# A change to a kernel

A Trainium2 kernel in raw Bass. Each change is traced through the code before it is run; then its result is given, and at the end why.

## The inputs

From the reference program:

~~~python
kernel_name = 'mk_recurrent_d4_jaxref_r8_f28c00'
~~~

The reference program's inputs, by name, type and shape:

~~~text
L0_attn_x: float32 [16, 512, 128]
L0_attn_Wq: float32 [128, 128]
L0_attn_Wk: float32 [128, 128]
L0_attn_Wv: float32 [128, 128]
L0_attn_Wo: float32 [128, 128]
L0_ffn_expert_embeddings: float32 [8, 128]
L0_ffn_first_linear: float32 [8, 256, 128]
L0_ffn_second_linear: float32 [8, 128, 256]
L1_attn_Mq: float32 [128, 512]
L1_attn_Mk: float32 [128, 512]
L1_attn_Mv: float32 [128, 128]
L1_ffn_wqkv: float32 [2, 128, 1536]
L1_ffn_q_scale: float32 [2, 64]
L1_ffn_k_scale: float32 [2, 64]
L1_ffn_wo: float32 [2, 512, 128]
L1_ffn_ln_g: float32 [2, 128]
L1_ffn_ln_b: float32 [2, 128]
L1_ffn_w1: float32 [2, 128, 682]
L1_ffn_b1: float32 [2, 682]
L1_ffn_w2: float32 [2, 341, 128]
L1_ffn_b2: float32 [2, 128]
L2_attn_Wqkv: float32 [384, 128]
L2_attn_bqkv: float32 [384]
L2_attn_Wpre: float32 [16, 16]
L2_attn_Wpost: float32 [16, 16]
L2_attn_Wout: float32 [128, 128]
L2_attn_bout: float32 [128]
L2_ffn_Wg: float32 [8, 128]
L2_ffn_bg: float32 [8]
L2_ffn_W1: float32 [8, 64, 128]
L2_ffn_W2: float32 [8, 128, 64]
L3_attn_W: float32 [128, 384]
L3_ffn_wg_red: float32 [16, 128]
L3_ffn_wg: float32 [8, 16]
L3_ffn_w1: float32 [8, 128, 512]
L3_ffn_b1: float32 [8, 512]
L3_ffn_w2: float32 [8, 512, 128]
L3_ffn_b2: float32 [8, 128]
~~~

## The kernel

This version passes the check below. Parts that the changes do not touch are left out, as marked.

~~~python
import math
from contextlib import ExitStack
import numpy as np
import concourse.bass as bass
from concourse import mybir
F32 = mybir.dt.float32
BF16 = mybir.dt.bfloat16
ALU = mybir.AluOpType
ACT = mybir.ActivationFunctionType
AX = mybir.AxisListType
P = 128
D = 128
T = 512
# ... lines 14 to 21 left out
        self.eng, self.sem, self.n = eng, sem, 0
# ... lines 23 to 31 left out
        def sb(name, shape, dt=F32):
            return ctx.enter_context(nc.sbuf_tensor(f"{tag}_{name}", shape, dt))
        def sem(name):
            return nc.alloc_semaphore(f"{tag}_{name}")
# ... lines 36 to 90 left out
        self.loop, self.at = loop, at
# ... lines 92 to 114 left out
    ident, w1, w2, expert = ahead.take("ident w1 w2 expert")
# ... lines 116 to 118 left out
def paired_attention_weights(nc, ctx, dram):
    S, W = 8, 64
    ahead = Ahead(nc, ctx, "a1", {"ident": [P, P], "wq": [D, S, 2, W], "wk": [D, 2, 2, 2, W], "wv": [D, D]})
    ident, wq, wk, wv = ahead.take("ident wq wk wv")
# ... lines 123 to 127 left out
def streamed_transformer_weights(nc, ctx, dram):
    H, W, L = 8, 64, 2
    ahead = Ahead(nc, ctx, "f1", {
        "ident": [P, P], "mask": [P, 2, P], "shift": [P, 2, P], "rotary": [P, 4, NC, W], "scale": [P, 2, L, W],
        "w_qkv": [D, L, 3 * H * W], "ln_g": [D, L], "ln_b": [D, L],
        "b1": [P, L, 2, 3], "b2": [P, L, D]})
    ident, mask, shift, rotary, scale = ahead.take("ident mask shift rotary scale")
    w_qkv, ln_g, ln_b, b1, b2 = ahead.take("w_qkv ln_g ln_b b1 b2")
    ahead.loads = [(ident[:], dram["ident"]), (w_qkv[:, 0], dram["L1_wqkv"][0]),
                   (rotary[:], dram["L1_rotary"]), (scale[:, 0], dram["L1_q_scale"].partition_broadcast(P)),
                   (scale[:, 1], dram["L1_k_scale"].partition_broadcast(P)), (mask[:], dram["L1_window_mask"]),
# ... lines 139 to 147 left out
    ident, w_in, w_out, pre, post = ahead.take("ident w_in w_out pre post")
# ... lines 149 to 164 left out
    place, home, before, steps, tile_no = ahead.take("place home before steps tile_no")
# ... lines 166 to 173 left out
        def sb(name):
            return ctx.enter_context(nc.sbuf_tensor(f"{tag}_{name}", [P, NC, D], F32))
        def sem(name):
            return nc.alloc_semaphore(f"{tag}_{name}")
# ... lines 178 to 216 left out
def paired_attention_phase(nc, tag, before_dram, x_dram, s_dram, routes, batches, ahead, following):
    G, S, W = 8, 8, 64
# ... lines 219 to 224 left out
    with nc.cleanup_on_exit(), ExitStack() as ctx:
        def sb(name, shape, dt=F32):
            return ctx.enter_context(nc.sbuf_tensor(f"{tag}_{name}", shape, dt))
        def sem(name):
            return nc.alloc_semaphore(f"{tag}_{name}")
# ... lines 230 to 235 left out
        ident, wq, wk, wv = ahead.take("ident wq wk wv")
# ... lines 237 to 241 left out
        neg_max = sb("neg_max", [P, 2, 2])
# ... lines 243 to 254 left out
        scores_ready, max_ready, probs_ready = sem("scores_ready"), sem("max_ready"), sem("probs_ready")
# ... lines 256 to 319 left out
        def _(act):
# ... lines 321 to 325 left out
            def keep_q(b, buf, s, bank):
                act.wait_ge(q_projected, b.of(S, s + 1))
                act.activation(q[:, buf, :, s, :], grouped(bank), ACT.Copy,
                               scale=1.0 / math.sqrt(W)).then_inc(q_ready, 1)
            def exps(j, s):
                rho, g = divmod(s, G)
                act.wait_ge(max_ready, j.of(STEPS, s + 1))
# ... lines 333 to 335 left out
                for r in range(2):
                    last = act.activation(probs[:, rho, r, g].rearrange("p s t -> p (s t)"),
                                          scores_ps[s % 2][:, r, :], ACT.Exp, bias=neg_max[:, s % 2, r:r + 1],
# ... lines 339 to 362 left out
        def _(dve):
# ... lines 364 to 367 left out
            def col_max(j, s):
                dve.wait_ge(scores_ready, j.of(STEPS, s + 1))
                dve.tensor_reduce(neg_max[:, s % 2], scores_ps[s % 2][:], AX.X, ALU.max,
                                  negate=True).then_inc(max_ready, 1)
# ... lines 372 to 375 left out
            def keep_k(b, buf, m, bank):
                rho, a = divmod(m, 2)
                dve.wait_ge(k_projected, b.of(4, m + 1))
                dve.tensor_copy(k[:, buf, rho, :, a, :], grouped(bank)).then_inc(k_ready, 1)
            def keep_v(b, buf, n):
                dve.wait_ge(v_projected, b.of(1, 1))
                for half in range(2):
                    lo = half * W
                    src = misc[n][lo:lo + W, :].rearrange("p (g r two d) -> p r g two d", g=4, r=S // 2, two=2)
                    dve.tensor_copy(v[lo:lo + W, buf, :, n * 4:n * 4 + 4, 0:DV],
# ... lines 386 to 451 left out
        def _(pe):
# ... lines 453 to 467 left out
            def products(b, buf, rho, part):
# ... lines 469 to 478 left out
                for m in range(4):
                    s = 4 * four + m
                    last = pe.matmul(out_ps[four][32 * m:32 * m + 32, :], v[:, buf, 2 * rho + r, s, :],
# ... lines 482 to 554 left out
def streamed_transformer_phase(nc, dram, tag, x_dram, s_dram, out_dram, batches, ahead, following):
    L, H, W = 2, 8, 64
    HP = H // 2
# ... lines 558 to 568 left out
    with nc.cleanup_on_exit(), ExitStack() as ctx:
        def sb(name, shape, dt=F32):
            return ctx.enter_context(nc.sbuf_tensor(f"{tag}_{name}", shape, dt))
        def sem(name):
            return nc.alloc_semaphore(f"{tag}_{name}")
# ... lines 574 to 580 left out
        ident, mask, shift, rotary, scale = ahead.take("ident mask shift rotary scale")
# ... lines 582 to 584 left out
        ident16, mask16 = sb("ident16", [P, P], BF16), sb("mask16", [P, 2, P], BF16)
# ... lines 586 to 597 left out
        row_max, neg_max = sb("row_max", [P, 2, HP]), sb("neg_max", [P, 2, HP])
# ... lines 599 to 613 left out
        ffn_weights, tables, pads = sem("ffn_weights"), sem("tables"), sem("pads")
# ... lines 615 to 621 left out
        scores_ready, max_ready, probs_ready = sem("scores_ready"), sem("max_ready"), sem("probs_ready")
# ... lines 623 to 788 left out
        def _(act):
# ... lines 790 to 795 left out
            def exps(b, item, c, hh):
                act.wait_ge(max_ready, b.of(2 * NC, unit(c, hh) + 1))
                if item >= 1 or c >= 1:
                    act.wait_ge(probs_turned, b.of(2 * NC, unit(c, hh) - 1))
                for hp in range(HP):
                    h = 2 * hp + hh
                    last = act.activation(probs[:, hh, hp, :], score_ps[hh][:, hp * P:(hp + 1) * P], ACT.Exp,
                                          bias=neg_max[:, hh, hp:hp + 1], scale=q_norms[:, item % 2, c, h:h + 1])
# ... lines 804 to 882 left out
        def _(dve):
# ... lines 884 to 904 left out
            dve.tensor_copy(ident16[:], ident[:]).then_inc(tables, 1)
            dve.tensor_copy(mask16[:], mask[:]).then_inc(tables, 1)
            def sum_squares(b, item, c, kind):
# ... lines 908 to 910 left out
                dve.tensor_reduce(sums[:, kind, :], heads(squares[:, kind, :]), AX.X, ALU.add).then_inc(sums_ready, 1)
# ... lines 912 to 926 left out
            def unit_max(b, item, c, hh):
                dve.wait_ge(scores_ready, b.of(2 * NC, 2 * c + hh + 1))
                chain(dve.tensor_reduce(row_max[:, hh, :], score_ps[hh][:].rearrange("p (h k) -> p h k", h=HP), AX.X,
                                        ALU.max, negate=True))
# ... lines 931 to 935 left out
                dve.tensor_tensor(neg_max[:, hh, :], row_max[:, hh, :], norms, ALU.mult).then_inc(max_ready, 1)
# ... lines 937 to 1037 left out
        def _(pe):
# ... lines 1039 to 1098 left out
            def scores(b, item, c):
# ... lines 1100 to 1103 left out
                for hh in range(2):
                    pe.matmul(score_ps[hh][:].rearrange("p (h k) -> p h k", h=HP), ident16[:],
                              mask16[:, min(c, 1):min(c, 1) + 1, :].to_broadcast([P, HP, P]), start=True, stop=False)
# ... lines 1107 to 1194 left out
            def body(j, n):
                for c in range(STEPS):
# ... lines 1197 to 1201 left out
                    if n == 0 and c == 2:
                        pe.wait_ge(tables, 2)
# ... lines 1204 to 1245 left out
class RoutedRows:
    E, I, K = 8, 512, 4
    WIDE, X, S, HOME, HALF = 3 * D + 2, slice(D + 2, 2 * D + 2), slice(2 * D + 2, 3 * D + 2), D, D + 1
# ... lines 1249 to 1251 left out
        def sb(name, shape, dt=F32):
            return ctx.enter_context(nc.sbuf_tensor(f"routed_{name}", shape, dt))
        E, I, K = self.E, self.I, self.K
# ... lines 1255 to 1258 left out
        self.ident = sb("ident", [P, P])
# ... lines 1260 to 1268 left out
def routed_experts_phase(nc, tag, routed_rows, out_dram, batches):
    E, I, K = routed_rows.E, routed_rows.I, routed_rows.K
# ... lines 1271 to 1274 left out
    with nc.cleanup_on_exit(), ExitStack() as ctx:
        def sb(name, shape, dt=F32):
            return ctx.enter_context(nc.sbuf_tensor(f"{tag}_{name}", shape, dt))
        def sem(name):
            return nc.alloc_semaphore(f"{tag}_{name}")
        def ps(name):
            return ctx.enter_context(nc.psum_tensor(f"{tag}_{name}_ps", [P, 512], F32))
        WIDE, X, S, HOME, HALF = (routed_rows.WIDE, routed_rows.X, routed_rows.S, routed_rows.HOME, routed_rows.HALF)
        out_flat = out_dram.rearrange("b t d -> (b t) d")
        ident, w1, w2, b1, b2 = routed_rows.ident, routed_rows.w1, routed_rows.w2, routed_rows.b1, routed_rows.b2
# ... lines 1285 to 1364 left out
        def _(dve):
# ... lines 1366 to 1383 left out
            def add_x(g):
                if g >= 4:
                    dve.wait_ge(y_scattered[g % 4], 16 * GROUP * (g // 4))
                dve.tensor_tensor(y_tiles[:, g % 4], scaled[:, g % 2], x_tiles[:, g % RING, :, X], ALU.add).then_inc(y_kept, 1)
# ... lines 1388 to 1432 left out
def upper_attention_phase(nc, dram, tag, x_dram, routed_rows, batches, ahead):
    ORDER = (0, 3, 1, 2)
# ... lines 1435 to 1438 left out
    X, S, HOME, HALF = routed_rows.X, routed_rows.S, routed_rows.HOME, routed_rows.HALF
# ... lines 1440 to 1449 left out
    with nc.cleanup_on_exit(), ExitStack() as ctx:
        def sb(name, shape, dt=F32):
            return ctx.enter_context(nc.sbuf_tensor(f"{tag}_{name}", shape, dt))
        def sem(name):
            return nc.alloc_semaphore(f"{tag}_{name}")
# ... lines 1455 to 1461 left out
        place, home, before, steps, tile_no = ahead.take("place home before steps tile_no")
# ... lines 1463 to 1472 left out
        slot = sb("slot", [P, batches * NC], mybir.dt.int32)
# ... lines 1474 to 1478 left out
        ident, ones = routed_rows.ident, sb("ones", [P, P])
# ... lines 1480 to 1484 left out
        masked = sb("masked", [P, 2, T])
        masked_score = sb("masked_score", [P, 1])
        neg_max = sb("neg_max", [P, 2])
# ... lines 1488 to 1500 left out
        max_ready, probs_ready, probs_turned = sem("max_ready"), sem("probs_ready"), sem("probs_turned")
# ... lines 1502 to 1528 left out
        def _(sp):
            def load_x(b):
                sp.dma_start(rows[:, b, :, X], x_rows[b]).then_inc(x_loaded[b], 16)
# ... lines 1532 to 1547 left out
        def _(pool):
# ... lines 1549 to 1557 left out
            def normalise(b):
# ... lines 1559 to 1562 left out
                pool.tensor_tensor(xn, rows[:, b.at, :, X], moments[:, :, 0:1].to_broadcast([P, NC, D]),
# ... lines 1564 to 1573 left out
            def scatter(b, c):
# ... lines 1575 to 1582 left out
                pool.indirect_dma_start(routed_rows.x, bass.IndirectOffsetOnAxis(ap=slot[:, row:row + 1], axis=0),
# ... lines 1584 to 1609 left out
        def _(act):
# ... lines 1611 to 1639 left out
            def exps(b, n, k):
                c = ORDER[k]
                act.wait_ge(max_ready, b.of(NC, k + 1))
                if c:
                    if n >= 1:
                        act.wait_ge(summed_ready, b.of(NC, k + 1 - NC))
                    act.activation(masked_prob[:, k:k + 1], masked_score[:], ACT.Exp, bias=neg_max[:, k % 2:k % 2 + 1],
# ... lines 1647 to 1649 left out
                act.activation(probs[:, k, 0:width(c)], masked[:, k % 2, 0:width(c)], ACT.Exp,
                               bias=neg_max[:, k % 2:k % 2 + 1], scale=1.0).then_inc(probs_ready, 1)
# ... lines 1652 to 1680 left out
        def _(dve):
# ... lines 1682 to 1689 left out
            dve.tensor_reduce(wg_norm[:], wg_sq[:], AX.X, ALU.add).then_inc(gate_weights, 1)
            def moments_of(b):
                dve.wait_ge(x_loaded[b], 16)
                for c in range(NC):
                    last = dve.bn_stats(stats[:, c, :], rows[:, b, c, X])
# ... lines 1695 to 1707 left out
            def route(g, i):
# ... lines 1709 to 1719 left out
                if i == 0:
                    op = dve.tensor_reduce(top[:, 0:N], x, AX.X, ALU.max)
# ... lines 1722 to 1727 left out
                if i == 4:
                    op = dve.tensor_reduce(top_rank[:, 0:N], eq[:, 0:N], AX.X, ALU.max)
# ... lines 1730 to 1732 left out
                if i == 6:
                    dve.wait_ge(exp_ready, g + 1)
                    op = dve.tensor_reduce(weight[:, 0:N], diff[:, 0:N], AX.X, ALU.add)
# ... lines 1736 to 1760 left out
                if i == 18:
                    op = dve.tensor_reduce(slot_sum[:, 0:N], taken[:, :, 0:N].rearrange("p e n -> p n e"), AX.X, ALU.add)
                if i == 19:
                    op = dve.tensor_copy(slot[:, r0:r1], slot_sum[:, 0:N])
# ... lines 1765 to 1778 left out
            def mask_scores(b, n, k):
                c = ORDER[k]
                dve.wait_ge(scores_ready, b.of(NC, k + 1))
                chain(dve.scalar_tensor_tensor(hit[:, 0:width(c)], score_ps[k % 2][:, 0:width(c)], 0.0,
                                               below[:, 0:width(c)], ALU.is_equal, ALU.max))
                if n >= 1 or k >= 2:
                    dve.wait_ge(probs_ready, b.of(NC, k - 1))
                dve.scalar_tensor_tensor(masked[:, k % 2, 0:width(c)], hit[:, 0:width(c)], MASKED,
                                         score_ps[k % 2][:, 0:width(c)], ALU.mult, ALU.add).then_inc(masked_ready, 1)
            def row_max(b, n, k):
                c = ORDER[k]
                dve.wait_ge(masked_ready, b.of(NC, k + 1))
                dve.tensor_reduce(neg_max[:, k % 2:k % 2 + 1], masked[:, k % 2, 0:width(c)], AX.X, ALU.max,
                                  negate=True).then_inc(max_ready, 1)
            def add_earlier(b, n, k):
                c, slot = ORDER[k], k % 2
# ... lines 1795 to 1797 left out
                if c == 0:
                    dve.tensor_copy(summed[:, slot, :], out_ps[slot][:, 0:VW]).then_inc(summed_ready, 1)
                else:
                    dve.wait_ge(earlier_kept, b.of(1, 1))
                    dve.scalar_tensor_tensor(summed[:, slot, :], earlier[:, n % 2, c - 1, :], masked_prob[:, k:k + 1],
                                             out_ps[slot][:, 0:VW], ALU.mult, ALU.add).then_inc(summed_ready, 1)
                dve.wait_ge(summed_ready, b.of(NC, k + 1))
                dve.reciprocal(inv_sum[:, slot:slot + 1], summed[:, slot, D:VW]).then_inc(inv_ready, 1)
# ... lines 1806 to 1816 left out
            def body(j, n):
                chain.restart()
                for k in range(STEPS):
# ... lines 1820 to 1822 left out
                    if exists(n + o1):
                        mask_scores(j.plus(o1), n + o1, k1)
# ... lines 1825 to 1835 left out
            chain(dve.tensor_reduce(tiles_of[:], over[:], AX.X, ALU.add))
# ... lines 1837 to 1841 left out
            dve.tensor_reduce(expert[:], past[:], AX.X, ALU.add)
# ... lines 1843 to 1845 left out
            chain(dve.tensor_reduce(tile_at[:], skipped[:], AX.X, ALU.add))
# ... lines 1847 to 1973 left out
def chunked_lora_phase(nc, dram, tag, x_dram, s_dram, out_dram, batches, following):
# ... lines 1975 to 1978 left out
    with nc.cleanup_on_exit(), ExitStack() as ctx:
        def sb(name, shape, dt=F32):
            return ctx.enter_context(nc.sbuf_tensor(f"{tag}_{name}", shape, dt))
        def sem(name):
            return nc.alloc_semaphore(f"{tag}_{name}")
# ... lines 1984 to 1987 left out
        ident = sb("ident", [P, P])
# ... lines 1989 to 2006 left out
        weights = sem("weights")
# ... lines 2008 to 2024 left out
        def _(sp):
            rows.load(sp, 0, 0)
            sp.dma_start(*loads[0]).then_inc(weights, 16)
            sp.wait_ge(rows.x_loaded, 16)
            for dst, src in loads[2::2]:
                sp.dma_start(dst, src).then_inc(weights, 16)
# ... lines 2031 to 2080 left out
        def _(act):
            act.wait_ge(rows.x_loaded, 16)
            for dst, src in loads[1::2]:
                act.dma_start(dst, src).then_inc(weights, 16)
# ... lines 2085 to 2122 left out
        def _(dve):
# ... lines 2124 to 2126 left out
            dve.wait_ge(weights, 16 * len(loads))
            def wide(a):
                return a.unsqueeze(2).to_broadcast([P, NC, E])
            def one_hot(dst, top_value):
                chain(dve.tensor_reduce(top_value[:], logits[:], AX.X, ALU.max))
                chain(dve.tensor_tensor(eq[:], logits[:], wide(top_value[:]), ALU.is_equal))
                chain(dve.tensor_tensor(eq[:], eq[:], rank[:], ALU.mult))
                chain(dve.tensor_reduce(top_rank[:], eq[:], AX.X, ALU.max))
# ... lines 2135 to 2141 left out
            def route_second():
                chain(dve.scalar_tensor_tensor(logits[:], first[:], -3.0e38, logits[:], ALU.mult, ALU.add))
# ... lines 2144 to 2183 left out
        def _(pe):
            pe.wait_ge(weights, 16 * len(loads))
# ... lines 2186 to 2234 left out
class Routes:
    CAPACITY = NB * T // 8
    GROUPS = 16
    DUMP = 16 * T
    WIDE = D + 4
    GATES, FIRST, HOME = D, D + 2, D + 3
    def __init__(self, nc, batches):
        def dram(name, shape, dt=F32):
            return nc.dram_tensor(f"routes_{name}", shape, dt, kind="Internal").ap()
        self.x_sorted = dram("x_sorted", ((self.GROUPS + 1 + 2 * batches) * T, self.WIDE))
        self.y_rows = dram("y_rows", (2 * NB * T + self.GROUPS * T, D))
        self.x_groups = self.x_sorted.rearrange("(g t p) d -> g p t d", t=NC, p=P)
        self.y_batches = self.y_rows.rearrange("(k b c p) d -> k b p c d", b=NB, c=NC, p=P)
def causal_attention_phase(nc, dram, tag, x_dram, s_dram, routes, batches, following):
    H, DH = 16, 8
    STEPS = 32
    NG = 16
    NPT = 4
    PV_LAG = 3
    E = 8
    GROUPS = ((0, 8), (8, 14), (14, 16)) if batches == 16 else ((0, batches),)
    COUNT = 8
    PICK_OPS, WEIGH_OPS, PLACE_OPS = 12, 6, 15
    ALL_OPS = PICK_OPS + WEIGH_OPS + PLACE_OPS
    MOST = max(NC * (last - first) for first, last in GROUPS)
    def group_at(n):
        for g, (first, last) in enumerate(GROUPS):
            if last - 3 == n:
                return g
        return None
    def place(s):
        tp, rest = divmod(s, 8)
        c, rp = divmod(rest, 2)
        return tp // 2, tp % 2, c, rp
    def place_first(s):
        t, p, c, rp = place(s)
        return t, p, NC - 1 - c, 1 - rp
    with nc.cleanup_on_exit(), ExitStack() as ctx:
        def sb(name, shape, dt=F32):
            return ctx.enter_context(nc.sbuf_tensor(f"{tag}_{name}", shape, dt))
        def sem(name):
            return nc.alloc_semaphore(f"{tag}_{name}")
        def ps(name, banks=1):
            shape = [P, 512] if banks == 1 else [P, banks, 512]
# ... lines 2279 to 2287 stand in the diff
        q = sb("q", [P, 2, T])
        q_less = sb("q_less", [P, 2, T])
        k = sb("k", [P, 2, 2, 2, T])
        v = sb("v", [P, 2, NC, H, 32])
        xn = sb("xn_all", [P, batches, NC, routes.WIDE])
        zeros = sb("zeros", [P, NC, D])
        w_gate = sb("w_gate", [D, E])
        rank = sb("rank", [P, E])
        below, ones = sb("below", [P, P]), sb("ones", [P, P])
        place_of, place_full, dump = sb("place_of", [P, E]), sb("place_full", [P, E]), sb("dump", [P, 1])
        logits, eq = sb("logits", [P, batches * NC, E]), sb("eq", [P, MOST, E])
        both, picks = sb("both", [P, 2, MOST, E]), sb("picks", [P, E, MOST])
        top, top2, second_rank = sb("top", [P, MOST]), sb("top2", [P, MOST]), sb("second_rank", [P, MOST])
        diff, weight = sb("diff", [P, MOST]), sb("weight", [P, 2, MOST])
        counts = sb("counts", [P, 2, E * MOST])
        start, at, fits = sb("start", [P, E * MOST]), sb("at", [P, E, MOST]), sb("fits", [P, E, MOST])
        carry, base = sb("carry", [P, E]), sb("base", [P, E])
        taken = sb("taken", [P, 2, MOST, E])
        taken_sum, aside = sb("taken_sum", [P, 2, MOST]), sb("aside", [P, 2, MOST])
        spare = sb("spare", [P, 2, batches * NC])
        home = sb("home", [P, batches * NC])
        to_rows = sb("to_rows", [P, 2, batches * NC], mybir.dt.int32)
        neg_max = sb("neg_max", [P, 2, NC, P])
        probsT = sb("probsT", [P, NPT, 4, T])
        outT = sb("outT", [P, 2, 4, T])
        inv_sum = sb("inv_sum", [P, H])
        o = sb("o", [P, NC, D])
        oT = sb("oT", [D, T])
        s_out = sb("s_out", [P, NC, D])
# ... lines 2317 to 2323 stand in the diff
        max_placed, q_less_ready = sem("max_placed"), sem("q_less_ready")
        scores_ready, max_ready = sem("scores_ready"), sem("max_ready")
        scoresT_ready, probsT_ready = sem("scoresT_ready"), sem("probsT_ready")
        select_begun, past_kept = sem("select_begun"), sem("past_kept")
        products_done = sem("products_done")
        outT_kept = sem("outT_kept")
        outT_kept_act = sem("outT_kept_act")
        out_turned, o_taken = sem("out_turned"), sem("o_taken")
        o_turned, oT_ready = sem("o_turned"), sem("oT_ready")
        y_ready, s_ready = sem("y_ready"), sem("s_ready")
        s_stored, s_free = sem("s_stored"), sem("s_free")
        zeros_ready, zeroed = sem("zeros_ready"), sem("zeroed")
        logits_done, logits_kept = sem("logits_done"), sem("logits_kept")
        diff_ready, exp_ready, picks_ready = sem("diff_ready"), sem("exp_ready"), sem("picks_ready")
        counted = sem("counted")
        slots_ready, scatter_begun, scattered = sem("slots_ready"), sem("scatter_begun"), sem("scattered")
        filled = sem("filled")
        dve_chain, route_chain = sem("dve_chain"), sem("route_chain")
        loads = [(ident[:], dram["ident"]), (mask[:], dram["causal"]), (w_q[:], dram["L0_wq"]),
                 (w_k[:], dram["L0_wk"]), (w_v[:], dram["L0_wv"]), (w_out[:], dram["L0_WoT"]),
                 (one_row[:], dram["L0_one_row"]), (parity[:], dram["L0_parity"]),
                 (w_gate[:], dram["L0_w_gate"]), (rank[:], dram["L3f_rank"]), (below[:], dram["L3f_below"]),
                 (place_of[:], dram["L0f_place_of"]), (place_full[:], dram["L0f_place_full"]), (dump[:], dram["L0f_dump"]),
                 (spare[:], dram["L0f_spare"][:, :, 0:batches * NC]),
                 (home[:], dram["L0f_home"][:, 0:batches * NC])]
        fill_groups = dram["L0f_fill"].rearrange("(g t p) d -> g p t d", t=NC, p=P)
        s_rows = s_dram.rearrange("b (c p) d -> b p c d", p=P)
        LAST = batches - 1
        def bodies(eng, body):
            for n in range(-1, batches + 1):
                body(Count(None, n), n)
        def has_scores(n):
            return n <= LAST - 1
        def has_scoresT(n):
            return 0 <= n <= LAST
        def pair_of(n, u):
            return (n % 2 + u) % 3
        block = ctx.enter_context(nc.Block())
        @block.sync
        def _(sp):
            rows.load(sp, 0, 0)
            sp.dma_start(*loads[0]).then_inc(weights, 16)
            sp.wait_ge(rows.x_loaded, 16)
            for dst, src in loads[2::2]:
                sp.dma_start(dst, src).then_inc(weights, 16)
# ... lines 2369 to 2395 left out
        def _(pool):
# ... lines 2397 to 2415 left out
            def keep_past(j, n, s):
                t, p, c, rp = place(s)
                pool.wait_ge(probsT_ready, j.of(STEPS, s + 1))
                pool.sem_inc(select_begun, 1)
                diagonal = probsT[:, (s // 2) % NPT, 2 * rp:2 * rp + 2, 0:P]
# ... lines 2421 to 2432 left out
        def _(act):
            act.wait_ge(rows.x_loaded, 16)
            for dst, src in loads[1::2]:
                act.dma_start(dst, src).then_inc(weights, 16)
            act.wait_ge(weights, 16 * len(loads))
# ... lines 2438 to 2440 left out
            def keep_k(b, buf, t):
                act.wait_ge(k_projected, b.of(2, t + 1))
                for p in range(2):
                    act.activation(k[:, buf, t, p, :], misc[:], ACT.Identity, scale=parity[:, p:p + 1],
                                   bias=one_row[:, p:p + 1]).then_inc(k_ready, 1)
            def exps(j, n, s):
                t, p, c, rp = place(s)
# ... lines 2448 to 2451 left out
                slot = ring[pair_of(n, 2 * s + 1)]
                act.activation(probsT[:, g % NPT, 2 * rp:2 * rp + 2, 0:m], slot[:, :, 0:m],
# ... lines 2454 to 2495 left out
        def _(dve):
# ... lines 2497 to 2514 left out
            def route(g, i):
# ... lines 2516 to 2527 left out
                if i == 0:
                    op = dve.tensor_reduce(top[:, 0:N], x, AX.X, ALU.max)
# ... lines 2530 to 2533 left out
                if i in (3, 9):
                    op = dve.tensor_reduce(top_rank, eq[:, 0:N], AX.X, ALU.max)
                if i == 4:
                    op = dve.tensor_tensor(best, eq[:, 0:N], per_row(top_rank), ALU.is_equal)
                if i == 5:
                    op = dve.scalar_tensor_tensor(x, best, -3.0e38, x, ALU.mult, ALU.add)
                if i == 6:
                    op = dve.tensor_reduce(top2[:, 0:N], x, AX.X, ALU.max)
# ... lines 2542 to 2574 left out
                if i == 23:
                    op = dve.tensor_tensor(carry[:], starts[:, :, N - 1],
                                           totals.rearrange("p (e n) -> p e n", e=E)[:, :, N - 1], ALU.add)
                if i == 24:
                    op = dve.tensor_tensor(starts, starts,
                                           counts[:, 0, 0:E * N].rearrange("p (e n) -> p e n", e=E), ALU.add)
                if i == 25:
                    op = dve.tensor_tensor(at[:, :, 0:N], starts, per_expert(place_of[:]), ALU.add)
                if i == 26:
                    op = dve.tensor_tensor(fits[:, :, 0:N], at[:, :, 0:N], per_expert(place_full[:]), ALU.is_lt)
                if i == 27:
                    op = dve.tensor_tensor(at[:, :, 0:N], at[:, :, 0:N], fits[:, :, 0:N], ALU.mult)
                if i in (28, 29):
                    op = dve.tensor_tensor(taken[:, i - 28, 0:N], both[:, i - 28, 0:N], by_row, ALU.mult)
                if i == 30:
                    op = dve.tensor_reduce(taken_sum[:, :, 0:N], taken[:, :, 0:N], AX.X, ALU.add)
                if i == 31:
                    op = dve.scalar_tensor_tensor(aside[:, :, 0:N], taken_sum[:, :, 0:N], 0.0, spare[:, :, r0:r1],
                                                  ALU.is_ge, ALU.mult)
                if i == 32:
                    op = dve.scalar_tensor_tensor(to_rows[:, :, r0:r1], taken_sum[:, :, 0:N], dump[:, 0:1],
                                                  aside[:, :, 0:N], ALU.add, ALU.add)
                op.then_inc(route_chain, 1)
            def route_step(n, s):
                g = group_at(n)
                if g is not None and 26 <= s:
                    route(g, 2 * (s - 26))
                    route(g, 2 * (s - 26) + 1)
                    if s == 31:
                        dve.wait_ge(route_chain, g * ALL_OPS + PICK_OPS)
                        dve.sem_inc(diff_ready, 1)
                g = group_at(n - 1)
                if g is not None:
                    if 2 <= s < 2 + WEIGH_OPS:
                        route(g, PICK_OPS + s - 2)
                    if s == 2 + WEIGH_OPS:
                        dve.wait_ge(route_chain, g * ALL_OPS + PICK_OPS + WEIGH_OPS)
                        dve.sem_inc(picks_ready, 1)
                    if COUNT < s <= COUNT + PLACE_OPS:
                        route(g, s - COUNT - 1 + PICK_OPS + WEIGH_OPS)
                    if s == COUNT + PLACE_OPS + 1:
                        dve.wait_ge(route_chain, (g + 1) * ALL_OPS)
                        dve.sem_inc(slots_ready, 1)
            rows.moments_of(dve, chain, 0)
# ... lines 2619 to 2626 stand in the diff
            chain(dve.memset(v[:], 0.0))
            chain(dve.memset(v[:, :, :, :, DH:DH + 1], 1.0))
            keep_logits(Count(None, 0))
            def row_max(j, n, s):
                t, p, c, rp = place_first(s)
                m = (c + 1) * P
# ... lines 2633 to 2640 stand in the diff
            def take_chunk(b, c):
                dve.wait_ge(out_turned, b.of(NC, c + 1))
                heads = misc[:].rearrange("p (h d) -> p h d", h=H)
                chain(dve.reciprocal(inv_sum[:].unsqueeze(2), heads[:, :, DH:DH + 1]))
                dve.tensor_tensor(o[:, c, :].rearrange("p (h d) -> p h d", h=H), heads[:, :, 0:DH],
                                  inv_sum[:].unsqueeze(2).to_broadcast([P, H, DH]), ALU.mult).then_inc(o_taken, 1)
            def keep_outT(b, buf, tp):
                dve.wait_ge(products_done, b.of(NG, NPT + 4 * tp + 4))
                dve.tensor_copy(outT[:, buf, tp, :], acc[:]).then_inc(outT_kept, 1)
            def body(j, n):
                if n >= 0:
                    chain.restart()
                for s in range(STEPS):
                    if n <= LAST - 1:
                        row_max(j, n, s)
                    if 0 <= n <= LAST and s == 2:
                        less_max(j, 1)
                    if n >= 1 and s == PV_LAG:
                        keep_outT(j.plus(-1), (n - 1) % 2, 3)
                    if 0 <= n <= LAST and s == 16 + PV_LAG:
                        if n >= 2:
                            dve.wait_ge(out_turned, j.of(NC, -4))
                        keep_outT(j, n % 2, 1)
                    if n <= LAST - 1 and s == 10:
                        dve.wait_ge(v_projected, j.of(1, 2))
                        dve.tensor_copy(v[:, (n + 1) % 2, :, :, 0:DH],
                                        misc[:].rearrange("p (c h d) -> p c h d", c=NC, h=H)).then_inc(v_ready, 1)
                    if n <= LAST - 2:
                        if s == 5:
                            rows.moments_of(dve, chain, j.plus(2).number())
                        if s == 9:
                            normalise(j.plus(2))
                        if s == 25:
                            keep_logits(j.plus(2))
                        if s == 12:
                            dve.wait_ge(rows.xn_turned, j.of(1, 3))
                            dve.tensor_copy(rows.xT[:], misc[:]).then_inc(rows.xT_ready, 1)
                    route_step(n, s)
                    if n <= LAST - 1 and s == 18:
                        less_max(j.plus(1), 0)
                    if n >= 1 and s in (14, 16, 26, 28):
                        take_chunk(j.plus(-1), (14, 16, 26, 28).index(s))
            bodies(dve, body)
        @block.tensor
        def _(pe):
            pe.wait_ge(weights, 16 * len(loads))
            pe.sem_inc(products_done, NPT)
            def project_q(b, t):
                pe.matmul(misc[:], w_q[:, t, :], rows.xT[:], start=True, stop=True).then_inc(q_projected, 1)
            def project_k(b, t):
                pe.matmul(misc[:], w_k[:, t, :], rows.xT[:], start=True, stop=True).then_inc(k_projected, 1)
            def pair_free(j, n, u):
                for back in range(2):
                    for w in range(u - 1 if back == 0 else 2 * STEPS - 1, -1, -1):
                        step, transposed = divmod(w, 2)
                        if pair_of(n - back, w) != pair_of(n, u):
                            continue
                        if transposed and has_scoresT(n - back):
                            pe.wait_ge(probsT_ready, j.plus(-back).of(STEPS, step + 1))
                            return
# ... lines 2701 to 2711 stand in the diff
                b, buf = j.plus(1), (n + 1) % 2
                if s % 16 == 0:
                    pe.wait_ge(q_ready, b.of(2, t + 1))
                if s % 8 == 0:
                    pe.wait_ge(k_ready, b.of(4, 2 * t + p + 1))
# ... lines 2717 to 2724 stand in the diff
                if s % 16 == 0:
                    pe.wait_ge(q_less_ready, j.of(2, t + 1))
                slot = ring[pair_of(n, 2 * s + 1)]
                m = T - c * P
                for a in range(2):
                    r = 32 * (2 * rp + a)
                    last = pe.matmul(slot[:, a, 0:m], k[r:r + 32, n % 2, t, p, c * P:(c + 1) * P],
                                     q_less[r:r + 32, t, c * P:T], start=True, stop=True)
                last.then_inc(scoresT_ready, 1)
            def products(b, buf, g):
                tp, c = divmod(g, NC)
                pe.wait_ge(past_kept, b.of(STEPS, 2 * g + 2))
                if g == 0:
                    pe.wait_ge(v_ready, b.of(1, 1))
                if c == 0:
                    if tp % 2 == 0:
                        pe.wait_ge(outT_kept, b.of(2, tp // 2 + 1))
                    else:
                        pe.wait_ge(outT_kept_act, b.of(2, tp // 2 + 1))
                for r in range(4):
                    last = pe.matmul(acc[32 * r:32 * r + 32, c * P:T], v[:, buf, c, 4 * tp + r, :],
                                     probsT[:, g % NPT, r, 0:T - c * P], start=(c == 0), stop=(c == NC - 1),
                                     skip_group_check=True)
                last.then_inc(products_done, 1)
            def place_max(b, t):
                pe.wait_ge(max_ready, b.of(STEPS, 16 * t + 16))
                for c in range(NC):
                    last = pe.transpose(misc[:, c * P:(c + 1) * P], neg_max[:, t, c, :], ident[:])
                last.then_inc(max_placed, 1)
            def turn_rows(b):
                pe.wait_ge(rows.xn_ready, b.of(NC, NC))
                for c in range(NC):
                    last = pe.transpose(misc[:, c * P:(c + 1) * P], xn[:, b.at, c, 0:D], ident[:])
                last.then_inc(rows.xn_turned, 1)
            def route(b):
                for c in range(NC):
                    last = pe.matmul(misc[:, c * E:(c + 1) * E], rows.xT[:, c * P:(c + 1) * P], w_gate[:], start=True,
                                     stop=True)
                last.then_inc(logits_done, 1)
            def count(g):
                N = NC * (GROUPS[g][1] - GROUPS[g][0])
                pe.wait_ge(picks_ready, g + 1)
                pe.matmul(misc[:, 0:E * N].rearrange("p (e n) -> p e n", e=E), below[:], picks[:, :, 0:N], start=True,
                          stop=True)
                pe.matmul(misc[:, E * N:2 * E * N].rearrange("p (e n) -> p e n", e=E), ones[:], picks[:, :, 0:N],
                          start=True, stop=True).then_inc(counted, 1)
            def body(j, n):
                if n >= 2:
                    pe.wait_ge(s_ready, j.of(1, -1))
# ... lines 2774 to 2781 stand in the diff
                        scoresT(j, n, s)
                    g, odd = divmod(s - 1 - PV_LAG, 2)
                    if odd == 0:
                        if g >= 0 and 0 <= n <= LAST:
                            products(j, n % 2, g)
                        if g < 0 and n >= 1:
                            products(j.plus(-1), (n - 1) % 2, g + NG)
                    if 0 <= n <= LAST and s == 2:
                        if n < 2:
                            pe.wait_ge(k_ready, j.of(4, 6))
                            pe.wait_ge(logits_kept, j.of(1, 2))
                        place_max(j, 1)
                    if s == COUNT and group_at(n - 1) is not None:
                        if n <= LAST - 1:
                            pe.wait_ge(k_ready, j.of(4, 8))
                        count(group_at(n - 1))
                    if n <= LAST - 1:
                        if s == 4:
                            if n >= 0:
                                pe.wait_ge(q_less_ready, j.of(2, 2))
                            else:
                                pe.wait_ge(logits_kept, 1)
                            project_q(j.plus(1), 1)
                        if s == 6:
                            pe.wait_ge(q_ready, j.of(2, 4))
                            project_k(j.plus(1), 1)
                        if s == 10:
                            if group_at(n - 1) is not None:
                                pe.wait_ge(route_chain, group_at(n - 1) * ALL_OPS + PICK_OPS + WEIGH_OPS + 1)
                            else:
                                pe.wait_ge(k_ready, j.of(4, 8))
                            for c in range(NC):
                                last = pe.matmul(misc[:, c * D:(c + 1) * D], rows.xT[:, c * P:(c + 1) * P], w_v[:],
                                                 start=True, stop=True)
                            last.then_inc(v_projected, 1)
                    if n <= LAST - 2 and s == 12:
                        pe.wait_ge(v_ready, j.of(1, 2))
                        turn_rows(j.plus(2))
                    if n >= 1 and s in (14, 16, 26, 28):
                        c = (14, 16, 26, 28).index(s)
                        if c == 0:
                            pe.wait_ge(outT_kept, j.of(2, 1))
                            if n <= LAST - 2:
# ... lines 2825 to 2830 left out
                            pe.wait_ge(o_taken, j.of(NC, c - NC))
                        if c == 2:
                            if n <= LAST - 2:
                                pe.wait_ge(logits_kept, j.of(1, 3))
                            elif n <= LAST - 1:
                                pe.wait_ge(q_less_ready, j.of(2, 3))
                            else:
                                pe.wait_ge(o_taken, j.of(NC, c - NC))
                        for tp in range(4):
                            last = pe.transpose(misc[:, tp * P:(tp + 1) * P],
                                                outT[:, (n - 1) % 2, tp, c * P:(c + 1) * P], ident[:])
                        last.then_inc(out_turned, 1)
                    if n <= LAST - 1 and s == 18:
                        if n >= 1:
                            pe.wait_ge(o_taken, j.of(NC, 2 - NC))
                        elif n <= LAST - 2:
                            pe.wait_ge(rows.xT_ready, j.of(1, 3))
                        place_max(j.plus(1), 0)
                    if n <= LAST - 2:
                        if s == 20:
                            pe.wait_ge(q_less_ready, j.of(2, 3))
                            project_q(j.plus(2), 0)
                        if s == 22:
                            pe.wait_ge(q_ready, j.of(2, 5))
                            project_k(j.plus(2), 0)
                        if s == 24:
                            pe.wait_ge(k_ready, j.of(4, 10))
                            route(j.plus(2))
                    if n >= 1 and s == 29:
                        pe.wait_ge(o_taken, j.of(NC, 0))
                        for c in range(NC):
                            last = pe.transpose(misc[:, c * P:(c + 1) * P], o[:, c, :], ident[:])
                        last.then_inc(o_turned, 1)
                    if n >= 1 and s == 31:
                        pe.wait_ge(oT_ready, j.of(1, 0))
                        for c in range(NC):
                            last = pe.matmul(misc[:, c * D:(c + 1) * D], oT[:, c * P:(c + 1) * P], w_out[:],
                                             start=True, stop=True)
                        last.then_inc(y_ready, 1)
            turn_rows(Count(None, 0))
            pe.wait_ge(rows.xT_ready, 1)
            first = Count(None, 0)
            project_q(first, 0)
            pe.wait_ge(q_ready, 1)
# ... lines 2875 to 2881 stand in the diff
    GROUPS = 16
    PER = GROUPS // E
    with nc.cleanup_on_exit(), ExitStack() as ctx:
        def sb(name, shape, dt=F32):
            return ctx.enter_context(nc.sbuf_tensor(f"{tag}_{name}", shape, dt))
        def sem(name):
            return nc.alloc_semaphore(f"{tag}_{name}")
        def ps(name):
            return ctx.enter_context(nc.psum_tensor(f"{tag}_{name}_ps", [P, 512], F32))
        ident, w1, w2, expert = ahead.take("ident w1 w2 expert")
        x = sb("x", [P, GROUPS, NC, routes.WIDE])
        xT = sb("xT", [D, 2, T])
        hidden = sb("hidden", [P, 2, K, T])
        y_tiles = sb("y_tiles", [P, GROUPS, NC, D])
        other, gate1, gate2 = (sb(name, [P, GROUPS * NC]) for name in ("other", "gate1", "gate2"))
        homes = sb("homes", [P, GROUPS * NC], mybir.dt.int32)
        turn_ps = [ps("turn0"), ps("turn1")]
        hidden_ps = [ps(f"hidden{n}") for n in range(4)]
        y_ps = [ps("y0"), ps("y1")]
        tables = sem("tables")
        loaded = [sem(f"loaded{g}") for g in range(GROUPS)]
        homes_ready, rows_scattered = sem("homes_ready"), sem("rows_scattered")
        turned, xT_kept = sem("turned"), sem("xT_kept")
        first_done, second_done = sem("first_done"), sem("second_done")
        first_ready, second_ready = sem("first_ready"), sem("second_ready")
        y_done, y_kept = sem("y_done"), sem("y_kept")
        dve_chain = sem("dve_chain")
        block = ctx.enter_context(nc.Block())
        @block.sync
        def _(sp):
            for g in range(4):
                sp.dma_start(x[:, g], routes.x_groups[g]).then_inc(loaded[g], 16)
            sp.wait_ge(loaded[3], 16)
            for g in range(4, GROUPS):
                sp.dma_start(x[:, g], routes.x_groups[g]).then_inc(loaded[g], 16)
            for n in range(len(following.loads)):
                following.load(sp, n)
            following.all_loaded(sp)
            sp.wait_ge(rows_scattered, 16 * GROUPS * NC)
        @block.gpsimd
        def _(pool):
            for g in range(GROUPS):
                pool.wait_ge(homes_ready, 1 if g < 4 else 2)
                pool.wait_ge(y_kept, g + 1)
# ... lines 2926 to 3015 left out
def mixed_attention_phase(nc, tag, x_dram, s_dram, batches, ahead):
# ... lines 3017 to 3023 left out
    NS, NPR, NT = 4, 4, 2
    with nc.cleanup_on_exit(), ExitStack() as ctx:
        def sb(name, shape, dt=F32):
            return ctx.enter_context(nc.sbuf_tensor(f"{tag}_{name}", shape, dt))
        def sem(name):
            return nc.alloc_semaphore(f"{tag}_{name}")
# ... lines 3030 to 3032 left out
        ident, w_in, w_out, pre, post = ahead.take("ident w_in w_out pre post")
# ... lines 3034 to 3042 left out
        neg_max = sb("neg_max", [P, NS])
# ... lines 3044 to 3055 left out
        scores_ready, max_ready, probs_ready = sem("scores_ready"), sem("max_ready"), sem("probs_ready")
# ... lines 3057 to 3147 left out
        def _(act):
            def exps(b, n, first):
                act.wait_ge(max_ready, b * U + (n + 1))
                if not first or n >= NPR:
                    act.wait_ge(probs_turned, b * U + (n - NPR + 1))
                act.activation(probs[:, n % NPR, :], scores_ps[n % NS][:], ACT.Exp, bias=neg_max[:, n % NS:n % NS + 1],
# ... lines 3154 to 3191 left out
        def _(dve):
# ... lines 3193 to 3218 left out
            def row_max(b, n, first):
# ... lines 3220 to 3222 left out
                dve.tensor_reduce(neg_max[:, n % NS:n % NS + 1], scores_ps[n % NS][:], AX.X, ALU.max,
                                  negate=True).then_inc(max_ready, 1)
# ... lines 3225 to 3360 left out
def constants():
# ... lines 3362 to 3385 left out
    slot = np.arange(Routes.DUMP)
    fill = np.zeros((Routes.DUMP, Routes.WIDE), np.float32)
    fill[:, Routes.FIRST], fill[:, Routes.HOME] = 8 - slot // Routes.CAPACITY, 2 * NB * T + slot
# ... lines 3389 to 3494 left out
~~~

## The check

Each version is built for the chip and then run in the instruction-level simulator with its race detector on. The run must end, and the outputs must be finite and agree with the reference within bounds. A version can fail by a data race, a semaphore race, a deadlock, NaN or inf, wrong values, a read of memory that it has not written, or a refusal by the build. The simulator fills memory that was never written with NaN and refuses most reads of bytes that still belong to an earlier tile.

## Change 1, to the kernel above

~~~diff
--- before.py
+++ after.py
@@ -2279,9 +2279,8 @@
             return ctx.enter_context(nc.psum_tensor(f"{tag}_{name}_ps", shape, F32))
         rows = Rows(nc, ctx, tag, x_dram)
         ident = sb("ident", [P, P])
-        ident16 = sb("ident16", [P, P], BF16)
         mask = sb("mask", [P, P])
-        mask16 = sb("mask16", [P, P], BF16)
+        mask_row = sb("mask_row", [P, T], BF16)
         w_q, w_k = sb("w_q", [D, 2, P]), sb("w_k", [D, 2, P])
         w_v, w_out = sb("w_v", [D, D]), sb("w_out", [D, D])
         one_row, parity = sb("one_row", [P, 2]), sb("parity", [P, 2])
@@ -2317,7 +2316,7 @@
         ring = [ps(f"pair{n}", 2) for n in range(3)]
         acc = ps("acc")
         misc = ps("misc")
-        weights, tables = sem("weights"), sem("tables")
+        weights = sem("weights")
         q_projected, q_ready = sem("q_projected"), sem("q_ready")
         k_projected, k_ready = sem("k_projected"), sem("k_ready")
         v_projected, v_ready = sem("v_projected"), sem("v_ready")
@@ -2619,8 +2618,8 @@
             dve.memset(neg_max[:], 0.0)
             normalise(Count(None, 0))
             dve.wait_ge(weights, 16 * len(loads))
-            dve.tensor_copy(ident16[:], ident[:])
-            dve.tensor_copy(mask16[:], mask[:]).then_inc(tables, 1)
+            dve.memset(mask_row[:, 0:T - P], 0.0)
+            chain(dve.tensor_copy(mask_row[:, T - P:T], mask[:]))
             dve.tensor_copy(xn[:, :, :, routes.HOME], home[:].rearrange("p (b c) -> p b c", c=NC))
             dve.wait_ge(rows.xn_turned, 1)
             dve.tensor_copy(rows.xT[:], misc[:]).then_inc(rows.xT_ready, 1)
@@ -2633,8 +2632,11 @@
                 b = j.plus(1)
                 dve.wait_ge(scores_ready, b.of(STEPS, s + 1))
                 at = 64 * rp + 16 * p + DH
-                dve.tensor_reduce(neg_max[:, t, c, at:at + 33:32], ring[pair_of(n, 2 * s)][:, :, 0:m], AX.X, ALU.max,
-                                  negate=True).then_inc(max_ready, 1)
+                slot = ring[pair_of(n, 2 * s)]
+                for a in range(2):
+                    last = dve.tensor_tensor_reduce(slot[:, a, 0:m], slot[:, a, 0:m], mask_row[:, T - m:T], -1.0, 3.0e38,
+                                                    ALU.add, ALU.min, neg_max[:, t, c, at + 32 * a:at + 32 * a + 1])
+                last.then_inc(max_ready, 1)
             def less_max(b, t):
                 dve.wait_ge(max_placed, b.of(2, t + 1))
                 dve.tensor_tensor(q_less[:, t, :], q[:, t, :], misc[:], ALU.add).then_inc(q_less_ready, 1)
@@ -2701,11 +2703,6 @@
                         if not transposed and n - back >= -1 and has_scores(n - back):
                             pe.wait_ge(max_ready, j.plus(1 - back).of(STEPS, step + 1))
                             return
-            def mask_scores(j, n, s):
-                t, p, c, rp = place_first(s)
-                for a in range(2):
-                    pe.matmul(ring[pair_of(n, 2 * s)][:, a, c * P:(c + 1) * P], ident16[:], mask16[:], start=True,
-                              stop=False, skip_group_check=True)
             def scores(j, n, s):
                 t, p, c, rp = place_first(s)
                 slot = ring[pair_of(n, 2 * s)]
@@ -2717,8 +2714,7 @@
                 for a in range(2):
                     r = 32 * (2 * rp + a)
                     last = pe.matmul(slot[:, a, 0:(c + 1) * P], q[r:r + 32, t, c * P:(c + 1) * P],
-                                     k[r:r + 32, buf, t, p, 0:(c + 1) * P], start=False, stop=True,
-                                     skip_group_check=True)
+                                     k[r:r + 32, buf, t, p, 0:(c + 1) * P], start=True, stop=True)
                 last.then_inc(scores_ready, 1)
             def scoresT(j, n, s):
                 t, p, c, rp = place(s)
@@ -2774,8 +2770,6 @@
                 for s in range(STEPS):
                     if has_scores(n):
                         pair_free(j, n, 2 * s)
-                        mask_scores(j, n, s)
-                    if has_scores(n):
                         scores(j, n, s)
                     if has_scoresT(n):
                         pair_free(j, n, 2 * s + 1)
@@ -2875,7 +2869,6 @@
             project_k(first, 0)
             pe.wait_ge(k_ready, 2)
             route(first)
-            pe.wait_ge(tables, 1)
             bodies(pe, body)
 def dispatched_experts_phase(nc, tag, routes, ahead, following):
     E, K = 8, 2
~~~

### Trace

1. The diff, in order.
 - Hunk 1: `ident16` and `mask16` (256 B per partition each) go; `mask_row` [P, 512] BF16 (1024 B) arrives.
 - Hunk 2: semaphore `tables` goes.
 - Hunk 3: the DVE prologue fills `mask_row`: memset of columns 0..383, chained copy of `mask` into 384..511.
 - Hunk 4: `row_max` becomes two `tensor_tensor_reduce` per step. Each rewrites one bank of the pair and puts one column in `neg_max`; one `max_ready` increment.
 - Hunk 5: `mask_scores` is removed.
 - Hunk 6: score matmuls become `start=True, stop=True`, with the check no longer skipped.
 - Hunk 7: the call of `mask_scores` goes.
 - Hunk 8: `pe.wait_ge(tables, 1)` goes.

2. Space. The growth is 1024 - 512 = 512 B per partition. The printed large tiles are k 16384, v 16384, xn 16·4·132·4 = 33792, probsT 32768 and outT 16384, and the other printed tiles bring the phase to about 157 KB. `Rows` and the following phase's tiles are partly left out, so the full total cannot be formed. The printed part is far below the roughly 208 KiB usable.

3. Mask alignment. The old matmul put the mask at columns `c * P:(c + 1) * P`, where ident16.T @ mask16 is mask16 itself.
 - The new slice is `mask_row[:, T - m:T]` with `m = (c + 1) * P`.
 - s = 0: place gives c = 0, so place_first gives c = 3, m = 512, slice 0:512. Zeros cover 0..383 and the mask covers 384..511, which is c·P = 384.
 - s = 4: c = 1, m = 256, slice 256:512. 128 zeros, then the mask at slot columns 128..255.
 - s = 31: place c = 3, so c = 0 and rp = 0, m = 128, slice 384:512, mask only.
 - All three match the old placement. Rows stay queries and columns stay keys.

4. Arithmetic. The arguments read as out, in0, in1, scale -1.0, initial 3.0e38, op0 add, op1 min, accumulator. That gives min over -(score + mask), which is -(max of score + mask), the value that `negate=True` with `ALU.max` produced.
 - Could the initial value win? The min with 3.0e38 only matters if every element is masked, and a causal row keeps its diagonal.
 - Could the mask be infinite? The old path multiplied it by identity zeros, and 0·inf would be NaN, so it was finite in bf16 already.
 - The order in which scale is applied is not shown by a printed line or stated by the Trainium skill; this is a residual doubt about the builder.

5. Operand legality. The PSUM page of the Trainium skill allows at most one tensor input from PSUM and requires VectorE writes there to be 4-byte. in0 is PSUM fp32, in1 is SBUF bf16, out is PSUM fp32, and the accumulator is SBUF fp32. The bf16 slice starts at an even byte. Each output spans at most 512 fp32, one bank. With only one SBUF tensor input, the hazard of two SBUF inputs in different quadrants does not arise.

6. Accumulator columns. The old `at:at + 33:32` names at and at + 32. The new `at + 32 * a` gives at and at + 32. For rp = 1, p = 1, at = 64 + 16 + 8 = 88, then 120, inside 128. Each column is written once per (t, c, rp, p).

7. Does the in-place write harm anyone? Out and in0 are the same access pattern, so each element is read before its own overwrite.
 - Readers of a scores slot after the max: `scoresT` recomputes from `q_less` into the pair of 2s+1, and `exps` reads that pair only. Nobody reads the score slot as scores.
 - The next PE write to the pair goes through `pair_free`, which waits `max_ready` at step + 1 for a scores user. That increment sits on the a = 1 instruction. The VectorE queue is strict FIFO and the engine drains its pipe between ops, so a = 0 has finished too.

8. Can PE collide with DVE in a bank? During DVE's ops on pair p, PE writes other pairs, `acc` or `misc`. First trips at n = -1: pair_of(-1, 2s) = (1 + 2s) % 3, so s = 0, 1, 2 use pairs 1, 0, 2. s = 3 returns to pair 1 and needs `max_ready` for step 0. In a middle trip n = 1, s = 1, the scores take pair (1 + 2) % 3 = 0, last held by w = 2·0 + 1 = 1: pair (1 + 1) % 3 = 2, no; w = 0: pair 1, no. The search goes into the previous body: w = 63, pair (0 + 63) % 3 = 0, transposed, hence a wait on `probsT_ready`. The last trip with scores, n = LAST - 1, follows the same rule. The search itself is unedited.

9. Accumulation bits. A score matmul now has `start=True` and clears its own bank's bits, then overwrites columns 0..m-1. The a = 0 and a = 1 matmuls use different row tiles, but also different banks, so the row-tile collision does not apply. DVE reads 0:m, exactly the columns written. Restoring the group check is harmless, since each matmul is a complete group.

10. `mask_row` initialisation. The copy follows `dve.wait_ge(weights, 16 * len(loads))`, so `mask` has landed. The copy is chained, and the chain's wait precedes later reads. The memset before it has no increment of its own; is its tail visible to the first `row_max`? It precedes the chained copy on the same FIFO queue, and the wait on the copy's completion covers it. The first read comes only after the `v` memsets, which chain as well. The two writes touch disjoint columns, 0..383 and 384..511. The body of the chain class is left out; it keeps its own counter `self.n`, and `Rows` helpers are handed the same object, so one extra link is counted there.

11. The dropped waits. `tables` was incremented before DVE's `xT` copy, and PE still waits `pe.wait_ge(rows.xT_ready, 1)` in its prologue. So PE loses no order on earlier DVE work. `ident` for transposes is covered by PE's `weights` wait. No printed line of this phase still names `tables`, `ident16` or `mask16`; left-out lines cannot be judged.

12. Reuse of `neg_max`. `place_max` waits `max_ready` at 16t + 16, still one increment per step. DVE at s = 2 passes `less_max` (waits `max_placed`) before row_max rewrites t = 1 from s = 16. The t = 0 half is consumed at s = 18 and rewritten at the next body's s = 0. The columns without a max keep the 0.0 of the initial memset. Counts are unchanged, so no wait can be starved.

13. Weighing. No fault follows from the printed lines. The riskiest new access is the DVE write into the score pair, closed by `pe.wait_ge(max_ready, j.plus(1 - back).of(STEPS, step + 1))`, with the increment on the second op. The remaining risk lies in the builder's treatment of `tensor_tensor_reduce` and in left-out lines. The forecast is a pass.

Verdict before the run: it passes the check (chance of passing: 80 in 100).

### Result

The version passed the check. It also gave the right result on a Trainium2 chip.

## Why change 1 passed

A near version failed with a data race:

~~~text
RaceCondition: Single-core race (core 0)
WRITE(a0_masked) without proper synchronization with prior op WRITE(a0_masked) which is DVE instruction #26, but this WRITE is only synchronized with DVE instructions through #25.
[cut]
~~~

From that version to this one:

~~~diff
--- before.py
+++ after.py
@@ -2281,5 +2281,5 @@
         ident = sb("ident", [P, P])
         mask = sb("mask", [P, P])
-        mask_row, masked = sb("mask_row", [P, T], BF16), sb("masked", [P, T], BF16)
+        mask_row = sb("mask_row", [P, T], BF16)
         w_q, w_k = sb("w_q", [D, 2, P]), sb("w_k", [D, 2, P])
         w_v, w_out = sb("w_v", [D, D]), sb("w_out", [D, D])
@@ -2635,5 +2635,5 @@
                 slot = ring[pair_of(n, 2 * s)]
                 for a in range(2):
-                    last = dve.tensor_tensor_reduce(masked[:, 0:m], slot[:, a, 0:m], mask_row[:, T - m:T], -1.0, 3.0e38,
+                    last = dve.tensor_tensor_reduce(slot[:, a, 0:m], slot[:, a, 0:m], mask_row[:, T - m:T], -1.0, 3.0e38,
                                                     ALU.add, ALU.min, neg_max[:, t, c, at + 32 * a:at + 32 * a + 1])
                 last.then_inc(max_ready, 1)
~~~

The easiest place to break was the elementwise output that `tensor_tensor_reduce` must write beside its reduced column. `row_max` issues two such instructions per step, and only `last.then_inc(max_ready, 1)` signals. The near version sent both outputs to `masked[:, 0:m]`. The message names a write to `a0_masked` against DVE instruction #26, ordered only through #25; the pair is likely the a = 0 and a = 1 instructions of one step, with no wait between them.

This version writes `slot[:, a, 0:m]`. `a` selects one 512-wide fp32 bank of the pair, so the two outputs share no bytes, and the reduced columns `at` and `at + 32` differ too. Within one body, consecutive steps use different pairs (1, 0, 2 at n = -1). A pair returns to DVE only after PE has passed `pe.wait_ge(max_ready, j.plus(1 - back).of(STEPS, step + 1))` or, after a transposed use, the wait on `probsT_ready`, has rewritten it, and has met `dve.wait_ge(scores_ready, b.of(STEPS, s + 1))`.

Overwriting the scores loses nothing: `exps` reads the pair of 2s + 1, which `scoresT` computes afresh from `q_less`. The score matmul's `start=True` takes over the clearing of the bits that the removed mask matmul did, and `mask_row` now supplies the mask. The deciding rule, from the message, is that two DVE writes to the same bytes need synchronisation even on one queue.

The trace in hindsight. The forecast was right. Steps 7 and 8 decided it: in-place output, no later reader, and reuse of the pair behind `max_ready`. The hazard of the near version, one a output over the other, was never asked as a question; steps 6 and 9 hold the closing facts, distinct columns and distinct banks, the latter only for the matmuls. Step 7 rested on "drains its pipe between ops"; the Vector page warns that this is no data-visibility fence, so that support is weak, though the simulator accepted one increment for both instructions. The result settles step 4's doubt about where scale is applied, and step 2's space total, which rested on left-out tiles. Step 10 rested on the left-out chain class. The chip run gave the right result as well.

To carry over. When one reduction is split into several unsynchronised DVE instructions, check that their full elementwise outputs, not only the reduced columns, are disjoint, and that the bytes overwritten have no later reader before the wait that frees them.
